# A change to a kernel

A Trainium2 kernel in raw Bass for eight cores. Each change is traced through the code before it is run; then its result is given, and at the end why.

## The inputs

From the reference program:

~~~python
kernel_name = 'mk_xattn_ffn_d4_seqx_r8_1b7636'
~~~

The reference program's inputs, by name, type and shape, before any split over the cores:

~~~text
x: float32 [8, 128, 128]
ctx_1024: float32 [8, 128, 128]
L0_xattn_in_proj_w: float32 [384, 128]
L0_xattn_in_proj_b: float32 [384]
L0_xattn_out_w: float32 [128, 128]
L0_xattn_out_b: float32 [128]
L0_ffn_ln_gamma: float32 [128]
L0_ffn_ln_beta: float32 [128]
L0_ffn_abel_w: float32 [128, 128]
L0_ffn_abel_b: float32 [128]
L0_ffn_moe_gate_w: float32 [128, 8]
L0_ffn_moe_gate_b: float32 [8]
L0_ffn_ew1: float32 [8, 128, 256]
L0_ffn_eb1: float32 [8, 256]
L0_ffn_ew2: float32 [8, 256, 128]
L0_ffn_eb2: float32 [8, 128]
L0_ffn_gens: float32 [3, 128, 128]
L0_ffn_gc_w: float32 [256, 1]
L0_ffn_gc_b: float32 [1]
L1_xattn_Wq: float32 [128, 128]
L1_xattn_bq: float32 [128]
L1_xattn_Wk: float32 [128, 128]
L1_xattn_bk: float32 [128]
L1_xattn_Wv: float32 [128, 128]
L1_xattn_bv: float32 [128]
L1_xattn_Wo: float32 [128, 128]
L1_xattn_bo: float32 [128]
L1_xattn_w1: float32 [64, 3]
L1_xattn_b1: float32 [64]
L1_xattn_w2: float32 [64, 64]
L1_xattn_b2: float32 [64]
L1_xattn_w3: float32 [1, 64]
L1_xattn_b3: float32 [1]
L1_ffn_w1: float32 [8, 512, 128]
L1_ffn_w2: float32 [8, 128, 256]
L1_ffn_router_w: float32 [8, 128]
L2_xattn_Wq: float32 [128, 128]
L2_xattn_Wk: float32 [128, 128]
L2_xattn_Wv: float32 [128, 128]
L2_xattn_Wo: float32 [128, 128]
L2_ffn_w_gate: float32 [512, 128]
L2_ffn_w_up: float32 [512, 128]
L2_ffn_w_down: float32 [128, 512]
L3_xattn_Wq: float32 [128, 512]
L3_xattn_Wkv: float32 [128, 1024]
L3_xattn_null_kv: float32 [2, 64]
L3_xattn_ln_q_g: float32 [512]
L3_xattn_ln_q_b: float32 [512]
L3_xattn_ln_out_g: float32 [512]
L3_xattn_ln_out_b: float32 [512]
L3_xattn_Wout: float32 [512, 128]
L3_ffn_gate_w: float32 [128, 8]
L3_ffn_gate_b: float32 [8]
L3_ffn_w1: float32 [8, 128, 512]
L3_ffn_b1: float32 [8, 512]
L3_ffn_w2: float32 [8, 512, 128]
L3_ffn_b2: float32 [8, 128]
~~~

## The kernel

This version passes the check below. Parts that the changes do not touch are left out, as marked.

~~~python
import concourse.bass as bass
from concourse import mybir
from contextlib import ExitStack
CORES = 8
T, D = 128, 128
NH, HD = 16, 8
GR, HG = 4, 4
E = 8
EPS = 1e-5
NEG = -1.0e30
LOG_T_MIN, LOG_T_MAX = -2.302585092994046, 2.302585092994046
LN2 = 0.6931471805599453
LOG_SCALE = -1.5 * LN2
MAGIC = 1.5 * 2.0 ** 23
LH, LD = 8, 64
INNER = LH * LD
BLOCKS = INNER // 128
SQUARINGS = 4
ROOT = 177.0 ** 0.5
X3 = 2.0 / 3.0
X1, X2 = X3 * (1 + ROOT) / 88, X3 * (1 + ROOT) / 352
X4, X5 = (-271 + 29 * ROOT) / (315 * X3), 11 * (-1 + ROOT) / (1260 * X3)
X6, X7 = 11 * (-9 + ROOT) / (5040 * X3), (89 - ROOT) / (5040 * X3 ** 2)
Y2 = (857 - 58 * ROOT) / 630
CONST_COLS = dict(ident=128, iota8=8, mask4=4, ind16=16, causal_q=128, causal_k=128)
PARAM_COLS = dict(
# ... lines 27 to 33 left out
LOADS = [("l0_wq", "l0_bv"), ("l0_wo", "gc_b"), ("l1_wq", "l1_gate"), ("l2_wq", "null_v"), ("l2_wg", "l2_wd"),
         ("l3_wq", "l3_b2")]
ROW_COLS = dict(l0_bo=128, l1_bo=128, abel_b=128)
MOE_W = [(256, 256, 2), (512, 256, 0), (512, 512, 4)]
EXPERTS_PER_LOAD = 2
def places(cols):
    at, out = 0, {}
    for name, width in cols.items():
        out[name] = (at, width)
        at += width
    return out, at
CONST_AT, CONST_N = places(CONST_COLS)
PARAM_AT, PARAM_N = places(PARAM_COLS)
ROW_AT, ROW_N = places(ROW_COLS)
def build(nc, x_in, ctx_in, gens_in, consts_in, params_in, rows_in, moe0_in, moe1_in, moe2_in, out):
    fp32, bf16, u32 = mybir.dt.float32, mybir.dt.bfloat16, mybir.dt.uint32
    ALU, ACT, AX = mybir.AluOpType, mybir.ActivationFunctionType, mybir.AxisListType
    moe_in = [moe0_in, moe1_in, moe2_in]
    HG_SCALE = HD ** -0.5
    ctx = ExitStack()
    with ctx:
        def sb(name, shape, dt=fp32):
            return ctx.enter_context(nc.sbuf_tensor(name, shape, dt))
        def sem(name):
            return ctx.enter_context(nc.semaphore(name))
# ... lines 59 to 67 left out
        def experts_of(tile, m):
            return tile[:].rearrange("p (e n) -> p e n", n=sum(MOE_W[m]))
        def expert(m, e):
            if m == 2 and e >= E // 2:
                return experts_of(moe0, 2)[:, e - E // 2]
            return experts_of([moe0, moe1, moe2][m], m)[:, e]
# ... lines 74 to 77 left out
        def const(name):
            at, n = CONST_AT[name]
            return consts[:, at:at + n]
        def par(name, lo=0, n=None):
            at, width = PARAM_AT[name]
            return params[:, at + lo:at + (width if n is None else lo + n)]
        def row(name, lo=0, n=None):
            at, width = ROW_AT[name]
            return rows[:, at + lo:at + (width if n is None else lo + n)]
# ... lines 87 to 100 left out
        V = sb("V", [T, 3, D])
# ... lines 102 to 106 left out
        def head_columns(half, first):
            at = half * 8 * 128 + first
            return Vz[:, at:at + 8 * (128 + HD)].rearrange("p (h s) -> p h s", s=128 + HD)[:, :, 0:HD]
# ... lines 110 to 113 left out
        F = sb("F", [128, 3, NH])
# ... lines 115 to 133 left out
        RING = 4
# ... lines 135 to 161 left out
        km = sb("km", [128, 5, BLOCKS])
        blocks = lambda a: a.rearrange("p (j n) -> p j n", j=BLOCKS)
        qe, o3, qs, qeT, EkT, Ek, Bd = [late[:, INNER * k:INNER * (k + 1)] for k in range(3, 10)]
        qeT, EkT, Bd = blocks(qeT), blocks(EkT), blocks(Bd)
        nullpart = blocks(late[:, 10 * INNER:10 * INNER + BLOCKS * LD])
        qg = late[:, 0:2 * INNER].rearrange("p (k n) -> p k n", k=2)
        gwo, V3 = blocks(wr[:, 0]), wr[:, 1]
        Bs = gjunk[:].rearrange("p k (s n) -> p (k s) n", n=LD)
# ... lines 170 to 177 left out
        bank = [ctx.enter_context(nc.psum_tensor(f"bank{i}", [128, 512], fp32)) for i in range(8)]
# ... lines 179 to 183 left out
        ones_made, vz_made, caus_made, bd_made, ident_made, gamma_made, gwo_made = [sem(n) for n in (
            "ones_made", "vz_made", "caus_made", "bd_made", "ident_made", "gamma_made", "gwo_made")]
        dchain, pchain = sem("dchain"), sem("pchain")
        x_ready, mv_ready, xn_ready, xnT_ps, xnT_ready = [sem(n) for n in (
            "x_ready", "mv_ready", "xn_ready", "xnT_ps", "xnT_ready")]
        kv_ps, k_ready, km_ready, v_ready = [sem(n) for n in ("kv_ps", "k_ready", "km_ready", "v_ready")]
        q_ps, q_ready, s_ps, max_ready, st_ps, exp_ready, av_done, oT_ready, out_ps = [
            sem(n) for n in ("q_ps", "q_ready", "s_ps", "max_ready", "st_ps", "exp_ready", "av_done",
                             "oT_ready", "out_ps")]
        vz_ready, tanh_gate = sem("vz_ready"), sem("tanh_gate")
        negF_ready, w1_made, stat_ready, stat_half, feat_ready, mlp_ps, mlp_ready, logt_ready, tinv_ready, ein_ready = [sem(n) for n in (
            "negF_ready", "w1_made", "stat_ready", "stat_half", "feat_ready", "mlp_ps", "mlp_ready", "logt_ready", "tinv_ready", "ein_ready")]
        gen_ps, gen2_ready, lift_ready, mid_ready, pw_ready, sq_ps, sq_ready = [sem(n) for n in (
            "gen_ps", "gen2_ready", "lift_ready", "mid_ready", "pw_ready", "sq_ps", "sq_ready")]
        turn_ready = sem("turn_ready")
        high_summed, low_summed = sem("high_summed"), sem("low_summed")
        head_exp_ready, rstd_ps, rstd_row_ready, q_scaled = [sem(n) for n in (
            "head_exp_ready", "rstd_ps", "rstd_row_ready", "q_scaled")]
        centred_ready, late_ready = sem("centred_ready"), sem("late_ready")
        wgt_ready, wT_ps, wT_ready, bias_ps = [sem(n) for n in ("wgt_ready", "wT_ps", "wT_ready", "bias_ps")]
        acc_done = [sem(f"acc_done{m}") for m in range(3)]
        veps_ready, rstd_ready, ve3_ready, rs3_ready, neghalf_made = [sem(n) for n in (
            "veps_ready", "rstd_ready", "ve3_ready", "rs3_ready", "neghalf_made")]
        lg_ps, gap_ready, gap_done = sem("lg_ps"), sem("gap_ready"), sem("gap_done")
        up_ps, h_ready, down_ps = [[sem(f"{n}{m}") for m in range(3)]
                                               for n in ("up_ps", "h_ready", "down_ps")]
        abel_ps, abel_ready, xres_ready, y_ready, yT_ps, yT_ready, r_ps, gz_ready, tanh_ready = [sem(n) for n in (
            "abel_ps", "abel_ready", "xres_ready", "y_ready", "yT_ps", "yT_ready", "r_ps", "gz_ready",
            "tanh_ready")]
        wabs_ready, wtot_ps, wsc_ready, wq_ready = [sem(n) for n in ("wabs_ready", "wtot_ps", "wsc_ready", "wq_ready")]
        xq_ready, xqT_ps, xqT_ready, asc_ready, gu_ps, gate_ready, hq_ready, hqT_ps, hqT_ready, dn_ps = [sem(n) for n in (
            "xq_ready", "xqT_ps", "xqT_ready", "asc_ready", "gu_ps", "gate_ready", "hq_ready", "hqT_ps", "hqT_ready", "dn_ps")]
        kT3_ps, kmax_ready, ekT_ready, ek_ps, ek_ready, v3_ps, v3_ready, ctx_ps, bd_ready, null_ready, null_made = [
            sem(n) for n in ("kT3_ps", "kmax_ready", "ekT_ready", "ek_ps", "ek_ready", "v3_ps", "v3_ready", "ctx_ps",
                             "bd_ready", "null_ready", "null_made")]
        lno_ps, lno_ready, q3_ps, qs_ready, qe_ready, qeT_ps, qeT_ready, o3_ps, o3_ready, o3T_ps, o3T_ready, y3_ps = [sem(n) for n in (
            "lno_ps", "lno_ready", "q3_ps", "qs_ready", "qe_ready", "qeT_ps", "qeT_ready", "o3_ps", "o3_ready", "o3T_ps", "o3T_ready", "y3_ps")]
        block = ctx.enter_context(nc.Block())
        HALVES = [slice(0, INNER // 2), slice(INNER // 2, INNER)]
        HEAD_HALVES = [slice(0, LH // 2), slice(LH // 2, LH)]
        QET_BANKS, O3_BANKS, O3T_BANKS = [1, 0], [2, 4], [3, 1]
        SCALED = 2.0 ** -SQUARINGS
        FOURTH = X2 * SCALED ** 4
        idt6 = ident.unsqueeze(1).broadcast_to([128, 6, 128])
        def flat(a):
            return a.rearrange("p a g n -> p (a g) n")
        TURN = {0: 1, 1: 2, 2: 3, 3: 4, 4: 5, 6: 6, 7: 7}
        CHUNKS = [w2 // 128 for _, w2, _ in MOE_W]
        S_BANKS = [[0, 1, 2, 5], [0, 1, 2, 3], [0, 1, 2, 3]]
        UP_RING = [[0, 1], [0, 1, 5, 3], [0, 1, 2, 3]]
        DOWN_BANKS = [[2, 3, 2, 3, 2, 3, 2, 7], [6, 7, 2], [6, 7]]
        up_at = lambda m, e: bank[UP_RING[m][e % len(UP_RING[m])]]
        down_at = lambda m, e: bank[DOWN_BANKS[m][e % len(DOWN_BANKS[m])]][:, 0:D]
        AV_BANKS = [[2, 5], [2, 3], [1, 2]]
        av_at = lambda K, half: bank[AV_BANKS[K][half]][:, 0:T]
        OUT_BANKS = [3, 5, 5]
        out_of = lambda K: bank[OUT_BANKS[K]][:, 0:D]
        ST_BANKS = [[3, 4, 0, 1], [7, 5, 4, 0], [6, 7, 5, 4]]
        RSTD_BANKS = {2: 0, 3: 6, 4: 5, 7: 6}
        RSTD_ROWS = {2: 1, 3: 2, 4: 3, 7: 4}
        LAG = [2, 3, 2]
        LATE = 6
        @block.sync
        def _(sp):
            def load_params(n):
                first, last = LOADS[n]
                lo, hi = PARAM_AT[first][0], sum(PARAM_AT[last])
                sp.dma_start(params[:, lo:hi], params_in[:, lo:hi]).then_inc(params_loaded[n], 16)
            def load_experts(m):
                for i in range(E // EXPERTS_PER_LOAD):
                    e = slice(EXPERTS_PER_LOAD * i, EXPERTS_PER_LOAD * (i + 1))
                    place, to = experts_of([moe0, moe1, moe2][m], m), e
                    if m == 2 and i >= E // EXPERTS_PER_LOAD // 2:
                        sp.wait_ge(down_ps[0], E)
                        place, to = experts_of(moe0, 2), slice(e.start - E // 2, e.stop - E // 2)
                    sp.dma_start(place[:, to, :], moe_in[m][:, e, :]).then_inc(moe_loaded[m][i], 16)
# ... lines 260 to 279 left out
        def _(pool):
            steps = [0]
            def link(ins):
                steps[0] += 1
                ins.then_inc(pchain, 1)
                pool.wait_ge(pchain, steps[0])
            def deviation(n):
                pool.wait_ge(veps_ready, n + 1 if n < 6 else n)
                nc.gpsimd.tensor_tensor(rstd[:, n:n + 1], veps[:, n:n + 1], neghalf[:], ALU.pow).then_inc(rstd_ready, 1)
            def deviation3(k):
                pool.wait_ge(ve3_ready, k + 1)
                nc.gpsimd.tensor_tensor(rs3[:, k:k + 1], ve3[:, k:k + 1], neghalf[:], ALU.pow).then_inc(rs3_ready, 1)
            nc.gpsimd.memset(ones[:], 1.0).then_inc(ones_made, 1)
            nc.gpsimd.memset(neghalf[:], -0.5).then_inc(neghalf_made, 1)
            nc.gpsimd.memset(log_gain[:], -LN2 - LOG_SCALE).then_inc(ones_made, 1)
            nc.gpsimd.memset(Vz[:], 0.0).then_inc(vz_made, 1)
            pool.wait_ge(vz_made, 1)
            for half in range(2):
                nc.gpsimd.memset(head_columns(half, 64 * (1 - half)), 1.0).then_inc(vz_made, 1)
            def value_columns(K):
                pool.wait_ge(v_ready, K + 1)
                if K:
                    pool.wait_ge(av_done, 2 * K)
                for half in range(2):
                    last = nc.gpsimd.tensor_copy(head_columns(half, 64 * half),
                                                 V[:, K, 64 * half:64 * half + 64].rearrange("p (h d) -> p h d", d=HD))
                last.then_inc(vz_ready, 1)
            def head_keys(K):
                pool.wait_ge(k_ready, K + 1)
                pool.wait_ge(st_ps, GR * K)
                in_group(Km[:], kT[:, K]).then_inc(km_ready, 1)
            def in_group(dst, src):
                return nc.gpsimd.tensor_tensor(dst.rearrange("p (s t) -> p s t", s=HG), src.unsqueeze(1).broadcast_to([D, HG, T]),
                                               const("mask4").unsqueeze(2).broadcast_to([D, HG, T]), ALU.mult)
            def weight_quant(k):
                w = par(("l2_wg", "l2_wu", "l2_wd")[k])
                link(nc.gpsimd.tensor_scalar(wr[:, 0], w, wsc[:, 1, k:k + 1], MAGIC, ALU.mult, ALU.add))
                link(nc.gpsimd.tensor_scalar(wr[:, 1], wr[:, 0], MAGIC, 1.0, ALU.subtract, ALU.min))
                nc.gpsimd.tensor_scalar(wq[:, k, :], wr[:, 1], -1.0, None, ALU.max).then_inc(wq_ready, 1)
                pool.wait_ge(wq_ready, k + 1)
            pool.wait_ge(neghalf_made, 1)
            deviation(0)
            pool.wait_ge(consts_loaded, 16)
            pool.wait_ge(gens_loaded, 16)
            link(nc.gpsimd.tensor_scalar(flat(scaled), flat(gen), X5 / X4 * SCALED, 0.0, ALU.mult, ALU.add))
            link(nc.gpsimd.tensor_tensor(flat(high), flat(scaled), idt6, ALU.add))
            value_columns(0)
            pool.wait_ge(gen2_ready, 2)
            link(nc.gpsimd.tensor_scalar(flat(scaled), flat(gen2), X6 / X4 * SCALED ** 2, 0.0, ALU.mult, ALU.add))
            link(nc.gpsimd.tensor_tensor(flat(high), flat(scaled), flat(high), ALU.add))
            nc.gpsimd.tensor_scalar(flat(scaled), flat(gen), SCALED, 0.0, ALU.mult, ALU.add).then_inc(high_summed, 1)
            pool.wait_ge(high_summed, 1)
            link(nc.gpsimd.tensor_tensor(flat(pw), flat(scaled), idt6, ALU.add))
            link(nc.gpsimd.tensor_scalar(flat(scaled), flat(gen2), Y2 * SCALED ** 2, 0.0, ALU.mult, ALU.add))
            nc.gpsimd.tensor_tensor(flat(pw), flat(scaled), flat(pw), ALU.add).then_inc(low_summed, 1)
            pool.wait_ge(params_loaded[1], 16)
            nc.gpsimd.tensor_scalar(gammac[:], par("ln_gamma"), (1.0 + EPS) ** -0.5, None, ALU.mult).then_inc(gamma_made, 1)
            deviation(1)
            pool.wait_ge(mv_ready, 1)
            pool.wait_ge(x_ready, 1)
            link(nc.gpsimd.tensor_tensor(rstd[:, 8:9], veps[:, 8:9], neghalf[:], ALU.pow))
            link(nc.gpsimd.tensor_scalar(xres[:, 0], x[:], mv[:, 1, 0:1], rstd[:, 8:9], ALU.subtract, ALU.mult))
            link(nc.gpsimd.tensor_tensor(xres[:, 1], xres[:, 0], x[:], ALU.add))
            value_columns(1)
            pool.wait_ge(abel_ready, 1)
            nc.gpsimd.tensor_scalar(abel[:, 1], abel[:, 0], 0.5, None, ALU.mult).then_inc(xres_ready, 1)
            pool.wait_ge(xres_ready, 1)
            nc.gpsimd.tensor_tensor(xres[:, 2], xres[:, 1], abel[:, 1], ALU.add).then_inc(xres_ready, 1)
            pool.wait_ge(masks_loaded, 16)
            nc.gpsimd.tensor_copy(causq[:], const("causal_q"))
            nc.gpsimd.tensor_copy(causk[:], const("causal_k")).then_inc(caus_made, 1)
            head_keys(1)
            pool.wait_ge(params_loaded[2], 16)
            for a, gain in enumerate((1.0 / (T * T), -1.0 / T, 1.0 / ((T - 1) * T))):
                nc.gpsimd.tensor_scalar(w1f[:, a], par("t_w1", 64 * a, 64), gain, None, ALU.mult).then_inc(w1_made, 1)
            nc.gpsimd.tensor_scalar(bqs[:], par("l1_bq"), HG_SCALE, None, ALU.mult).then_inc(w1_made, 1)
            deviation(2)
            pool.wait_ge(sq_ready, SQUARINGS + 2)
            nc.gpsimd.memset(Bd, 0.0).then_inc(bd_made, 1)
            pool.wait_ge(null_ready, 1)
            nc.gpsimd.tensor_tensor(nullpart, km[:, 3].unsqueeze(2).broadcast_to([128, BLOCKS, LD]),
                                    par("null_v").unsqueeze(1).broadcast_to([128, BLOCKS, LD]), ALU.mult).then_inc(null_made, 1)
            deviation(3)
            value_columns(2)
            head_keys(2)
            deviation(4)
            pool.wait_ge(q_ready, 3)
            pool.wait_ge(wsc_ready, 1)
            weight_quant(0)
            weight_quant(1)
            deviation(5)
            weight_quant(2)
            pool.wait_ge(params_loaded[5], 16)
            nc.gpsimd.tensor_tensor(gwo, par("l3_wo").rearrange("p (j d) -> p j d", j=BLOCKS),
                                    par("lno_g").unsqueeze(2).broadcast_to([128, BLOCKS, D]), ALU.mult).then_inc(gwo_made, 1)
            deviation3(0)
            deviation3(1)
            deviation(7)
        @block.scalar
        def _(act):
            copy = lambda dst, src: nc.scalar.activation(dst, src, ACT.Copy)
            def norm_turned(n):
                act.wait_ge(xnT_ps, TURN[n])
                src = bank[4][:, xnT_at]
                if n in (3, 7):
                    copy(rstd_row[:], src).then_inc(centred_ready, 1)
                else:
                    copy(xnT[:, n], src).then_inc(xnT_ready, 1)
            def keys_values(K, ps):
                act.wait_ge(kv_ps, K + 1)
# ... lines 390 to 393 left out
                if K == 2:
                    copy(kT[:, K], bank[ps][:, 0:128]).then_inc(k_ready, 1)
                elif K == 1:
                    nc.scalar.activation(kT[:, K], bank[ps][:, 0:128], ACT.Identity, bias=par(f"l{K}_bk"),
# ... lines 398 to 402 left out
            def values_copied(K, ps):
                copy(V[:, K], bank[ps][:, 128:256]).then_inc(v_ready, 1)
            def attention(K):
                if K != 1:
# ... lines 407 to 410 left out
                if K:
                    act.wait_ge(rstd_ps, RSTD_ROWS[2 * K])
                    copy(rstd_row[:], bank[RSTD_BANKS[2 * K]][:, 0:T]).then_inc(rstd_row_ready, 1)
                else:
                    act.wait_ge(q_ps, 1)
                if K == 1:
# ... lines 417 to 439 left out
                    act.wait_ge(ones_made, 2)
                    act.wait_ge(st_ps, 2 * GR)
                    nc.scalar.activation(tinv[:], logt[:], ACT.Exp, scale=-1.0, bias=log_gain[:]).then_inc(tinv_ready, 1)
                    act.wait_ge(tinv_ready, 1)
                    for h in range(HG):
                        nc.scalar.activation(Ex[:, T * h:T * (h + 1)], bank[ST_BANKS[1][0]][:, T * h:T * (h + 1)], ACT.Exp,
                                             scale=tinv[:, h:h + 1]).then_inc(head_exp_ready, 1)
                    for r in range(1, GR):
                        cols = slice(HG * T * r, HG * T * (r + 1))
                        act.wait_ge(ein_ready, r)
                        last = nc.scalar.activation(Ex[:, cols], Ein[:, cols], ACT.Exp)
                        last.then_inc(exp_ready, 2 if r == 1 else 1)
                else:
                    if K == 0:
                        nc.scalar.activation(qT[:, 0], src, ACT.Identity, bias=par("l0_bq")).then_inc(q_ready, 1)
                        values_copied(0, 3)
                        for a in range(2):
                            act.wait_ge(gen_ps, a + 1)
                            copy(gen2[:, a], bank[6 + a][:, 0:384].rearrange("p (g n) -> p g n", g=3)).then_inc(gen2_ready, 1)
                    for r in range(GR):
                        act.wait_ge(st_ps, GR * K + r + 1)
                        if K and r == 0:
                            act.wait_ge(av_done, 2 * K)
                        nc.scalar.activation(Ex[:, HG * T * r:HG * T * (r + 1)], bank[ST_BANKS[K][r]][:], ACT.Exp,
                                             scale=HG_SCALE).then_inc(exp_ready, 1)
                    if K == 0:
                        act.preload_act_table(ACT.Gelu)
            def squared_half(k, a):
                act.wait_ge(sq_ps, 2 * k + a + 1)
                return copy(pws[(k + 1) % 2][:, a], bank[6 + a][:, 0:384].rearrange("p (g n) -> p g n", g=3))
            def linear_keys():
                act.wait_ge(kmax_ready, 3)
                for j in range(BLOCKS):
                    nc.scalar.activation(EkT[:, j], bank[6][:, T * j:T * (j + 1)], ACT.Exp, bias=km[:, 1, j:j + 1],
                                         accum_out=km[:, 2, j:j + 1])
                nc.scalar.activation(km[:, 3], km[:, 0], ACT.Exp).then_inc(ekT_ready, 1)
            def experts(m):
                if m:
                    norm_turned([1, 3, 7][m])
                def router():
                    act.wait_ge(gap_ready, m + 1)
                    if m == 1:
                        nc.scalar.activation(pr[:], lg[:, 1], ACT.Exp, bias=sm[:, 1, 0:1],
                                             accum_out=sm[:, 1, 1:2]).then_inc(gap_done, 1)
                    else:
                        nc.scalar.activation(sm[:, m, 1:2], sm[:, m, 0:1], ACT.Tanh, scale=0.5).then_inc(gap_done, 1)
                if m == 0:
                    router()
                    act.wait_ge(abel_ps, 1)
                    nc.scalar.activation(abel[:, 0], bank[5][:, 0:128], ACT.Gelu).then_inc(abel_ready, 1)
                for e in range(E):
                    if m != 1 and e == 3:
                        act.wait_ge(wT_ps, 1 if m == 0 else 2)
                        if m == 0:
                            copy(late_wgt[:], bank[4][:, 0:2 * T])
                        copy(wT[:], bank[4][0:E, oT_at]).then_inc(wT_ready, 1)
                    src = up_at(m, e)
                    act.wait_ge(up_ps[m], e + 1)
                    if e >= RING:
                        act.wait_ge(down_ps[m], e - RING + 1)
                    if m == 1:
                        nc.scalar.activation(hg[:, e % RING], src[:, 0:256], ACT.Tanh, scale=0.5).then_inc(tanh_gate, 1)
                    else:
                        bias_at = sum(MOE_W[m][:2])
                        for c in range(CHUNKS[m]):
                            last = nc.scalar.activation(hs[:, e % RING, 128 * c:128 * (c + 1)], src[:, 128 * c:128 * (c + 1)],
                                                        ACT.Gelu, bias=expert(m, e)[:, bias_at + c:bias_at + c + 1])
                        last.then_inc(h_ready[m], 1)
                    if m == 0 and e == 0:
                        squared_half(1, 0).then_inc(turn_ready, 1)
                    if m == 0 and e == 1:
                        squared_half(1, 1).then_inc(sq_ready, 1)
                    if m and e == 0:
                        router()
                    if m == 1 and 2 <= e < 5:
                        act.wait_ge(params_loaded[4], 16)
                        nc.scalar.activation([qs, qe, o3][e - 2], par(("l2_wg", "l2_wu", "l2_wd")[e - 2]), ACT.Abs,
                                             accum_out=wabs[:, e - 2:e - 1]).then_inc(wabs_ready, 1)
                if m == 0:
                    act.wait_ge(yT_ps, 1)
                    copy(yT[:], bank[4][:, xnT_at]).then_inc(yT_ready, 1)
                    act.wait_ge(gz_ready, 2)
                    nc.scalar.activation(gz[:, 3:4], gz[:, 2:3], ACT.Tanh).then_inc(tanh_ready, 1)
                    act.preload_act_table(ACT.Exp)
            def bit_ffn():
                act.preload_act_table(ACT.Silu)
                act.wait_ge(gu_ps, 1)
                act.wait_ge(asc_ready, 1)
                for c in HALVES:
                    nc.scalar.activation(hgate[:, c], bank[0][:, c], ACT.Silu, scale=asc[:, 4:5]).then_inc(gate_ready, 1)
                act.preload_act_table(ACT.Exp)
            def linear_attention():
                norm_turned(6)
                act.wait_ge(lno_ps, 1)
                copy(lno, bank[6][:, 0:256].rearrange("p (k n) -> p k n", k=2)).then_inc(lno_ready, 1)
                for i, c in enumerate(HALVES):
                    act.wait_ge(qs_ready, i + 1)
                    nc.scalar.activation(qe[:, c], qs[:, c], ACT.Exp).then_inc(qe_ready, 1)
                for i, c in enumerate(HALVES):
                    act.wait_ge(qeT_ps, i + 1)
                    copy(qeT.rearrange("p j t -> p (j t)")[:, c], bank[QET_BANKS[i]][:, c]).then_inc(qeT_ready, 1)
                for i, c in enumerate(HALVES):
                    act.wait_ge(o3T_ps, i + 1)
                    copy(o3T.rearrange("p j t -> p (j t)")[:, c], bank[O3T_BANKS[i]][:, c]).then_inc(o3T_ready, 1)
                act.preload_act_table(ACT.Gelu)
            act.preload_act_table(ACT.Exp)
# ... lines 546 to 549 left out
            experts(0)
            act.wait_ge(v3_ps, 1)
            copy(V3, bank[7][:]).then_inc(v3_ready, 1)
            attention(1)
            experts(1)
# ... lines 555 to 559 left out
        def _(dve):
            steps = [0]
            def link(ins):
                steps[0] += 1
                ins.then_inc(dchain, 1)
                dve.wait_ge(dchain, steps[0])
            def signal(ins):
                steps[0] += 1
                ins.then_inc(dchain, 1)
                return steps[0]
            mask = const("mask4").unsqueeze(2).broadcast_to([128, HG, T])
            def layer_norm(n):
                src = out_of(n // 2) if n in (1, 3, 5) else x[:]
                link(nc.vector.bn_stats(bn[:], src))
                link(nc.vector.bn_aggr(mv[:, n], bn[:]))
                if n == 6:
                    nc.vector.tensor_scalar(xn[:, n], x[:], mv[:, n, 0:1], None, ALU.subtract).then_inc(xn_ready, 1)
                    link(nc.vector.tensor_scalar(ve3[:, 2:3], mv[:, n, 1:2], EPS, EPS, ALU.add, ALU.mult))
                    return
                shift = EPS ** 2 / (1.0 + EPS) if n == 1 else EPS
                nc.vector.tensor_scalar(veps[:, n:n + 1], mv[:, n, 1:2], shift, None, ALU.add).then_inc(veps_ready, 1)
                if n == 1:
                    nc.vector.tensor_scalar(veps[:, 8:9], mv[:, 1, 1:2], EPS, None, ALU.add).then_inc(mv_ready, 1)
                    residual(0)
                    series_sum(1)
                if n in (2, 3, 4, 5, 7):
                    nc.vector.tensor_scalar(xn[:, n], src, mv[:, n, 0:1], None, ALU.subtract).then_inc(xn_ready, 1)
                    if n == 3:
                        residual(1)
                    if n in (3, 7):
                        dve.wait_ge(rstd_ps, RSTD_ROWS[n])
                        dve.wait_ge(centred_ready, 1 if n == 3 else 2)
                        nc.vector.tensor_tensor(xnT[:, n], rstd_row[:], bank[RSTD_BANKS[n]][:, 0:T],
                                                ALU.mult).then_inc(xnT_ready, 1)
                    return
                dve.wait_ge(rstd_ready, n + 1 if n < 6 else n)
                nc.vector.tensor_scalar(xn[:, n], src, mv[:, n, 0:1], rstd[:, n:n + 1], ALU.subtract,
                                        ALU.mult).then_inc(xn_ready, 1)
            def series_fourth():
                dve.wait_ge(gens_loaded, 16)
                dve.wait_ge(gen2_ready, 2)
                nc.vector.scalar_tensor_tensor(flat(lift), flat(gen), X1 / (X2 * SCALED), flat(gen2), ALU.mult,
                                               ALU.add).then_inc(lift_ready, 1)
            def halves(ps):
                return [(a, bank[ps + a][:, 0:384].rearrange("p (g n) -> p g n", g=3)) for a in range(2)]
            def series_eighth():
                dve.wait_ge(gen_ps, 3)
                dve.wait_ge(high_summed, 1)
                for a, fourth in halves(6):
                    nc.vector.scalar_tensor_tensor(mid[:, a], gen2[:, a], X3 * SCALED ** 2 / FOURTH, fourth, ALU.mult, ALU.add)
                    last = nc.vector.scalar_tensor_tensor(high[:, a], fourth, X7 / X4 * FOURTH, high[:, a], ALU.mult, ALU.add)
                last.then_inc(mid_ready, 1)
            def series_sum(a):
                dve.wait_ge(gen_ps, 4 + a)
                dve.wait_ge(low_summed, 1)
                nc.vector.scalar_tensor_tensor(pw[:, a], bank[6 + a][:, 0:384].rearrange("p (g n) -> p g n", g=3), X4 * FOURTH,
                                               pw[:, a], ALU.mult, ALU.add).then_inc(pw_ready, 1)
# ... lines 617 to 629 left out
            def rotation_step(k):
                dve.wait_ge(sq_ps, 2 * SQUARINGS + k)
                nc.vector.tensor_copy([rot23, rot][k][:, 0:D], bank[6][:, 0:128]).then_inc(sq_ready, 1)
                if k == 1:
                    dve.wait_ge(sq_ready, SQUARINGS + 2)
                    nc.vector.scalar_tensor_tensor(gjunk[:, 1], rot[:, 0:D], 1.0, par("gc_m"), ALU.mult, ALU.mult,
                                                   accum_out=rot[:, D:D + 1]).then_inc(sq_ready, 1)
# ... lines 637 to 676 left out
            def residual(K):
                sums[0] += 1
                nc.vector.tensor_copy(x[:], out_of(K)).then_inc(x_ready, 1)
            def link_x(ins):
                sums[0] += 1
                ins.then_inc(x_ready, 1)
                dve.wait_ge(x_ready, sums[0])
            sums = [0]
            def masked_keys():
                dve.wait_ge(params_loaded[0], 16)
                dve.wait_ge(k_ready, 1)
                nc.vector.tensor_tensor(Km[:].rearrange("p (s t) -> p s t", s=HG), kT[:, 0].unsqueeze(1).broadcast_to([D, HG, T]),
                                        mask, ALU.mult).then_inc(km_ready, 1)
            def statistics():
                def squares(first, end):
                    dve.wait_ge(stat_half, 1) if end == NH - 2 else dve.wait_ge(stat_ready, (end - 1) // HG + 1)
                    for h in range(first, end):
                        e = Ein[:, T * h:T * (h + 1)]
                        last = nc.vector.scalar_tensor_tensor(Ex[:, T * h:T * (h + 1)], e, 1.0, e, ALU.mult, ALU.mult,
                                                              accum_out=zsum[:, 1, h:h + 1])
                    return last
# ... lines 698 to 700 left out
                def maxima(r):
                    dve.wait_ge(s_ps, GR + r + 1)
                    nc.vector.tensor_reduce(negF[:, HG * r:HG * (r + 1)], bank[S_BANKS[1][r]][:].rearrange("p (s t) -> p s t", t=T),
                                            AX.X, ALU.max, negate=True).then_inc(negF_ready, 1)
# ... lines 705 to 719 left out
                linear_sums()
                dve.wait_ge(ek_ps, 1)
                nc.vector.tensor_copy(Ek, bank[6][:]).then_inc(ek_ready, 1)
                dve.wait_ge(mlp_ps, 3)
                nc.vector.tensor_scalar(logt[:], bank[3][:, 0:NH], LOG_T_MIN, LOG_T_MAX, ALU.max,
                                        ALU.min).then_inc(logt_ready, 1)
                dve.wait_ge(tinv_ready, 1)
                for r in range(1, GR):
                    dve.wait_ge(st_ps, GR + r + 1)
                    nc.vector.tensor_tensor(Ein[:, HG * T * r:HG * T * (r + 1)].rearrange("p (s t) -> p s t", s=HG),
                                            bank[ST_BANKS[1][r]][:].rearrange("p (s t) -> p s t", s=HG),
                                            tinv[:, HG * r:HG * (r + 1)].unsqueeze(2).broadcast_to([128, HG, T]),
                                            ALU.mult).then_inc(ein_ready, 1)
                linear_context()
            def linear_key_maxima():
                dve.wait_ge(kT3_ps, 1)
                dve.wait_ge(params_loaded[3], 16)
                nc.vector.tensor_reduce(km[:, 0], bank[6][:].rearrange("p (j t) -> p j t", j=BLOCKS), AX.X,
                                        ALU.max).then_inc(kmax_ready, 1)
            def linear_key_shift():
                dve.wait_ge(kmax_ready, 1)
                link(nc.vector.tensor_tensor(km[:, 0], km[:, 0], par("null_k"), ALU.max))
                nc.vector.tensor_scalar(km[:, 1], km[:, 0], -1.0, None, ALU.mult).then_inc(kmax_ready, 1)
                dve.wait_ge(kmax_ready, 2)
                nc.vector.tensor_tensor(km[:, 0], par("null_k"), km[:, 1], ALU.add).then_inc(kmax_ready, 1)
            def linear_sums():
                dve.wait_ge(ekT_ready, 1)
                link(nc.vector.tensor_tensor(km[:, 2], km[:, 2], km[:, 3], ALU.add))
                link(nc.vector.reciprocal(km[:, 4], km[:, 2]))
                nc.vector.tensor_scalar(km[:, 4], km[:, 4], 8.0, None, ALU.mult).then_inc(null_ready, 1)
            def linear_context():
                dve.wait_ge(ctx_ps, 1)
                dve.wait_ge(null_made, 1)
                dve.wait_ge(bd_made, 1)
                for s in range(2):
                    rr = slice(64 * s, 64 * s + 64)
                    last = nc.vector.tensor_tensor(Bs[rr], bank[6][rr].rearrange("p (j e) -> p j e", j=BLOCKS)[:, :, rr],
                                                   nullpart[rr], ALU.add)
                link(last)
                for s in range(2):
                    rr = slice(64 * s, 64 * s + 64)
                    last = nc.vector.tensor_tensor(Bd[rr, :, rr], Bs[rr],
                                                   km[rr, 4].unsqueeze(2).broadcast_to([64, BLOCKS, LD]), ALU.mult)
                last.then_inc(bd_ready, 1)
            def experts(m):
                layer_norm([1, 3, 7][m])
                if m == 0:
                    dve.wait_ge(xnT_ps, TURN[1])
                    dve.wait_ge(gamma_made, 1)
                    nc.vector.tensor_scalar(xnT[:, 1], bank[4][:, xnT_at], gammac[:], par("ln_beta"), ALU.mult,
                                            ALU.add).then_inc(xnT_ready, 1)
                gate_scores(m)
                lag = LAG[1]
                if m == 1:
                    for t in range(2):
                        gated_first(t)
# ... lines 776 to 835 left out
            def gated_first(t):
                src = up_at(1, t)
                dve.wait_ge(tanh_gate, t + 1)
                if t >= RING:
                    dve.wait_ge(down_ps[1], t - RING + 1)
                gates[t] = signal(nc.vector.scalar_tensor_tensor(hg[:, t % RING], hg[:, t % RING], 1.0, src[:, 0:256], ALU.add,
                                                                 ALU.mult))
            def gated(t):
                dve.wait_ge(dchain, gates[t])
                nc.vector.tensor_tensor(hs[:, t % RING, 0:256], up_at(1, t)[:, 256:512], hg[:, t % RING], ALU.mult)\
                    .then_inc(h_ready[1], 1)
            gates = {}
            def gate_scores(m):
                dve.wait_ge(lg_ps, m + 1)
                src = bank[4][:, lg_at]
                s = sm[:, m]
                if m == 1:
                    link(nc.vector.tensor_copy(lg[:, 1], src))
                    nc.vector.tensor_reduce(s[:, 0:1], lg[:, 1], AX.X, ALU.max, negate=True).then_inc(gap_ready, 1)
                else:
                    link(nc.vector.tensor_tensor(lg[:, m], src, par("l0_gate_b" if m == 0 else "l3_gate_b"), ALU.add))
                    link(nc.vector.max(mx[:, m], lg[:, m]))
                    nc.vector.tensor_tensor(s[:, 0:1], mx[:, m, 1:2], mx[:, m, 0:1], ALU.subtract).then_inc(gap_ready, 1)
            def top_softmax(m, first, second):
                weights, inverse, total = lg[:, m], sm[:, m, 2:3], sm[:, m, 1:2]
                dve.wait_ge(gap_done, m + 1)
                inverted = signal(nc.vector.reciprocal(inverse, total))
                first()
                dve.wait_ge(dchain, inverted)
                halved = signal(nc.vector.tensor_scalar(weights, pr[:], inverse, 0.5, ALU.mult, ALU.mult))
                second()
                dve.wait_ge(dchain, halved)
                link(nc.vector.max(mx[:, m], weights))
# ... lines 869 to 888 left out
            def wgt_step(ins, m):
                ins.then_inc(wgt_ready, 1)
                dve.wait_ge(wgt_ready, m + 1)
            def weight_scales():
                dve.wait_ge(wtot_ps, 1)
                link(nc.vector.tensor_scalar(wsc[:, 0], bank[4][:, 0:3], 1.0 / (D * 512), 1e-5, ALU.mult, ALU.max))
                nc.vector.reciprocal(wsc[:, 1], wsc[:, 0]).then_inc(wsc_ready, 1)
            def quant_scales(sc, guard):
                link(nc.vector.tensor_scalar(sc[:, 1:2], sc[:, 0:1], guard, 1.0 / 127.0, ALU.max, ALU.mult))
                link(nc.vector.reciprocal(sc[:, 2:3], sc[:, 1:2]))
# ... lines 899 to 931 left out
            def linear_attention():
# ... lines 933 to 960 left out
                for i, h in enumerate(HEAD_HALVES):
                    dve.wait_ge(o3_ps, i + 1)
                    nc.vector.tensor_tensor(heads(o3)[:, h], heads(bank[O3_BANKS[i]][:])[:, h],
                                            qh[:, 2, h].unsqueeze(2).broadcast_to([T, LH // 2, LD]), ALU.mult).then_inc(o3_ready, 1)
                dve.wait_ge(o3_ready, 2)
                link(nc.vector.bn_stats(bn3[:, 1], o3))
# ... lines 967 to 986 left out
        def _(pe):
            mm = nc.tensor.matmul
            def keys_values(K, ps):
                wk, wv = par(f"l{K}_wk"), par(f"l{K}_wv")
                if K == 0:
                    pe.wait_ge(ctx_loaded, 16)
                    pe.wait_ge(params_loaded[0], 16)
                mm(bank[ps][:, 0:128], wk, ctxT[:], start=True, stop=True)
                mm(bank[ps][:, 128:256], ctxT[:], wv, start=True, stop=True).then_inc(kv_ps, 1)
            def turn_norm(n):
                pe.wait_ge(xn_ready, n + 1)
                nc.tensor.transpose(bank[4][:, xnT_at], xn[:, n], ident).then_inc(xnT_ps, 1)
            def scale_row(n):
                pe.wait_ge(rstd_ready, n + 1 if n < 6 else n)
                mm(bank[RSTD_BANKS[n]][:, 0:T], rstd[:, n:n + 1].broadcast_to([T, D]), ident, start=True,
                   stop=True).then_inc(rstd_ps, 1)
            def attention(K):
# ... lines 1004 to 1020 left out
                def scores(r):
                    rr = slice(32 * r, 32 * r + 32)
                    dst = bank[S_BANKS[K][r]]
                    mm(dst[:], qT[rr, K // 2], Km[rr], start=K < 2, stop=True).then_inc(s_ps, 1)
                def scores_turned(*groups):
                    for s in range(HG):
                        cols = slice(T * s, T * (s + 1))
                        for r in groups:
                            rr = slice(32 * r, 32 * r + 32)
                            mm(bank[ST_BANKS[K][r]][:, cols], Km[rr, cols], qT[rr, K // 2], start=K < 2 and s == 0,
                               stop=True, skip_group_check=True)
                def less_maxima(r):
                    if K == 1:
                        pe.wait_ge(negF_ready, r + 1)
                    else:
                        pe.wait_ge(max_ready, GR * (K // 2) + r + 1)
                    dst = bank[ST_BANKS[K][r]]
                    for s in range(HG):
                        h = HG * r + s
                        shift, unit = (negF[:, h:h + 1], ident) if K == 1 else (negmb[:, K // 2, h:h + 1], identb[:])
                        last = mm(dst[:, T * s:T * (s + 1)], shift.broadcast_to([T, T]), unit,
                                  start=False, stop=True, skip_group_check=True)
                    last.then_inc(st_ps, 1)
# ... lines 1044 to 1058 left out
                if K == 1:
                    for r in range(GR):
                        scores(r)
                    scores_turned(0, 1, 2)
                    pe.wait_ge(ekT_ready, 1)
                    for j in range(BLOCKS):
                        last = nc.tensor.transpose(bank[6][:, 128 * j:128 * (j + 1)], EkT[:, j], ident)
                    last.then_inc(ek_ps, 1)
                    less_maxima(0)
                    pe.wait_ge(stat_ready, 1)
# ... lines 1069 to 1088 left out
                    mm(bank[3][:, 0:NH], par("t_w3")[0:64], tmlp[:, 1], start=False, stop=True).then_inc(mlp_ps, 1)
                    pe.wait_ge(ek_ready, 1)
                    pe.wait_ge(v3_ready, 1)
                    for j in range(BLOCKS):
                        cols = slice(128 * j, 128 * (j + 1))
                        last = mm(bank[6][:, cols], Ek[:, cols], V3[:, cols], start=True, stop=True)
                    last.then_inc(ctx_ps, 1)
                    for r in range(GR):
                        values(r)
# ... lines 1098 to 1144 left out
            def causal(r):
                mm(bank[S_BANKS[2][r]][:], identb[:], causq[:].unsqueeze(1).broadcast_to([128, HG, T]), start=True, stop=False)
            def causal_turned(r):
                mm(bank[ST_BANKS[2][r]][:], identb[:], causk[:].unsqueeze(1).broadcast_to([128, HG, T]), start=True, stop=True)
            def keep_clock(n, ps=7):
                for _ in range(n):
                    mm(bank[ps][:, 0:128], ones[:], ones[:], start=True, stop=True)
            def linear_keys():
                pe.wait_ge(params_loaded[3], 16)
                for j in range(BLOCKS):
                    last = mm(bank[6][:, T * j:T * (j + 1)], par("l3_wk", 128 * j, 128), ctxT[:], start=True, stop=True)
                last.then_inc(kT3_ps, 1)
            def linear_values():
                pe.wait_ge(params_loaded[3], 16)
                mm(bank[7][:], ctxT[:], par("l3_wv"), start=True, stop=True).then_inc(v3_ps, 1)
            def product_half(left, right, ps, a):
                for k in range(3):
                    last = mm(bank[ps + a][:, 128 * k:128 * k + 128], left[:, 1 - a, k, :], right[:, a, k, :], start=True,
                              stop=True)
                return last
            def product(left, right, ps):
                product_half(left, right, ps, 0)
                return product_half(left, right, ps, 1)
# ... lines 1168 to 1181 left out
            def turned(k):
                pe.wait_ge(turn_ready, k)
                for i in range(3):
                    last = nc.tensor.transpose(bank[7][:, 128 * i:128 * (i + 1)], pws[(k + 1) % 2][:, 0, i, :], ident)
                last.then_inc(sq_ps, 1)
            def rotation_step(k):
                pe.wait_ge(sq_ready, SQUARINGS + k)
                mm(bank[6][:, 0:128], pw[:, 1, 1 - k, :], pw[:, 0, 2, :] if k == 0 else rot23[:], start=True,
                   stop=True).then_inc(sq_ps, 1)
            def experts(m):
                n = [1, 3, 7][m]
                turn_norm(n)
                if m:
                    scale_row(n)
                    keep_clock(1)
                else:
                    squaring(0, (1,))
                pe.wait_ge(xnT_ready, TURN[n])
                w1 = MOE_W[m][0]
                def router():
                    mm(bank[4][:, lg_at], xnT[:, n], par(["l0_gate", "l1_gate", "l3_gate"][m]), start=True,
                       stop=True).then_inc(lg_ps, 1)
                if m == 0:
                    router()
                    mm(bank[5][:, 0:128], ones[0:1, 0:T], row("abel_b"), start=True, stop=False)
                    mm(bank[5][:, 0:128], xnT[:, n], par("abel_w"), start=False, stop=True).then_inc(abel_ps, 1)
                def up(e):
                    ring = len(UP_RING[m])
                    if e % EXPERTS_PER_LOAD == 0:
                        pe.wait_ge(moe_loaded[m][e // EXPERTS_PER_LOAD], 16)
                    if e >= ring:
                        pe.wait_ge(h_ready[m], e - ring + 1)
                    for c in range(w1 // 128):
                        cols = slice(128 * c, 128 * (c + 1))
                        last = mm(up_at(m, e)[:, cols], expert(m, e)[:, cols], xnT[:, n], start=True, stop=True)
                    last.then_inc(up_ps[m], 1)
# ... lines 1218 to 1231 left out
                def router_turned():
                    pe.wait_ge(wgt_ready, m + 1)
                    if m == 0:
                        pe.wait_ge(abel_ready, 1)
                        for i in range(2):
                            mm(bank[4][:, T * i:T * (i + 1)], wgt[:, 0, LATE + i:LATE + i + 1].broadcast_to([T, D]), ident,
                               start=True, stop=True)
                    nc.tensor.transpose(bank[4][0:E, oT_at], wgt[:, m], ident).then_inc(wT_ps, 1)
                def second_biases():
                    pe.wait_ge(wT_ready, 1 if m == 0 else 2)
                    mm(bank[5][:, 0:D], wT[:], par("l0_b2" if m == 0 else "l3_b2")[0:E], start=True, stop=True).then_inc(bias_ps, 1)
# ... lines 1243 to 1291 left out
            def linear_attention():
# ... lines 1293 to 1298 left out
                pe.wait_ge(gwo_made, 1)
                for j in range(BLOCKS):
                    mm(bank[6][:, 0:128], par("lno_b", j, 1).broadcast_to([128, T]), par("l3_wo", 128 * j, 128),
                       start=j == 0, stop=j == BLOCKS - 1)
                for j in range(BLOCKS):
                    last = mm(bank[6][:, 128:256], ones[:], gwo[:, j], start=j == 0, stop=j == BLOCKS - 1, skip_group_check=True)
                last.then_inc(lno_ps, 1)
                keep_clock(9)
                for j in range(BLOCKS):
                    cols = slice(128 * j, 128 * (j + 1))
                    pe.wait_ge(qe_ready, j // 2 + 1)
                    turned = nc.tensor.transpose(bank[QET_BANKS[j // 2]][:, cols], qe[:, cols], ident)
                    if j % 2:
                        turned.then_inc(qeT_ps, 1)
                keep_clock(1)
                pe.wait_ge(bd_ready, 1)
                for j in range(BLOCKS):
                    pe.wait_ge(qeT_ready, j // 2 + 1)
                    last = mm(bank[O3_BANKS[j // 2]][:, 128 * j:128 * (j + 1)], qeT[:, j], Bd[:, j], start=True, stop=True)
                    if j % 2:
                        last.then_inc(o3_ps, 1)
                keep_clock(1)
                for j in range(BLOCKS):
                    cols = slice(128 * j, 128 * (j + 1))
                    pe.wait_ge(o3_ready, j // 2 + 1)
                    turned = nc.tensor.transpose(bank[O3T_BANKS[j // 2]][:, cols], o3[:, cols], ident)
                    if j % 2:
                        turned.then_inc(o3T_ps, 1)
                keep_clock(1)
                for j in range(BLOCKS):
                    pe.wait_ge(o3T_ready, j // 2 + 1)
                    last = mm(bank[5][:, 0:128], o3T[:, j], gwo[:, j], start=j == 0, stop=j == BLOCKS - 1)
                last.then_inc(y3_ps, 1)
            pe.wait_ge(ones_made, 1)
# ... lines 1333 to 1360 left out
def kernel(**inputs):
# ... lines 1362 to 1365 left out
    def col(v):
        v = np.reshape(v, (-1,))
        if v.shape[0] < 128:
            v = np.concatenate([v, np.zeros((128 - v.shape[0],), v.dtype)])
        return np.reshape(v, (-1, 128)).T
    def wide(v, k=128):
        return np.broadcast_to(np.reshape(v, (1, -1)), (k, v.size))
    def pad(a):
        return np.concatenate([a, np.zeros((128 - a.shape[0], a.shape[1]), a.dtype)])
    def chunks(a):
        return np.concatenate(np.split(a, a.shape[0] // 128), axis=1)
# ... lines 1377 to 1414 left out
    def first(w1):
        return w1.transpose(1, 0, 2)
    def second(w2):
        e, h, d = w2.shape
        return w2.reshape(e, h // 128, 128, d).transpose(2, 0, 1, 3).reshape(128, e, h // 128 * d)
    def first_bias(b1):
        return b1.reshape(b1.shape[0], -1, 128).transpose(2, 0, 1)
# ... lines 1422 to 1432 left out
    args = [nc.dram_tensor(k, a.shape, mybir.dt.from_np(a.dtype), kind="ExternalInput").ap() for k, a in in_maps[0].items()]
    args.append(nc.dram_tensor("out", (T, D), mybir.dt.float32, kind="ExternalOutput").ap())
# ... lines 1435 to 1438 left out
~~~

## The check

Each version is built for the chip and then run in the instruction-level simulator with its race detector on. The run must end, and the outputs must be finite and agree with the reference within bounds. A version can fail by a data race, a semaphore race, a deadlock, NaN or inf, wrong values, a read of memory that it has not written, or a refusal by the build. The simulator fills memory that was never written with NaN and refuses most reads of bytes that still belong to an earlier tile.

## Change 1, to the kernel above

~~~diff
--- before.py
+++ after.py
@@ -213,8 +213,8 @@
         wabs_ready, wtot_ps, wsc_ready, wq_ready = [sem(n) for n in ("wabs_ready", "wtot_ps", "wsc_ready", "wq_ready")]
         xq_ready, xqT_ps, xqT_ready, asc_ready, gu_ps, gate_ready, hq_ready, hqT_ps, hqT_ready, dn_ps = [sem(n) for n in (
             "xq_ready", "xqT_ps", "xqT_ready", "asc_ready", "gu_ps", "gate_ready", "hq_ready", "hqT_ps", "hqT_ready", "dn_ps")]
-        kT3_ps, kmax_ready, ekT_ready, ek_ps, ek_ready, v3_ps, v3_ready, ctx_ps, bd_ready, null_ready, null_made = [
-            sem(n) for n in ("kT3_ps", "kmax_ready", "ekT_ready", "ek_ps", "ek_ready", "v3_ps", "v3_ready", "ctx_ps",
+        kT3_ps, kmax_ready, ekT_ready, ek_ps, ek_ready, v3_ps, v3_ready, ctx_ps, ctx_copied, bd_ready, null_ready, null_made = [
+            sem(n) for n in ("kT3_ps", "kmax_ready", "ekT_ready", "ek_ps", "ek_ready", "v3_ps", "v3_ready", "ctx_ps", "ctx_copied",
                              "bd_ready", "null_ready", "null_made")]
         lno_ps, lno_ready, q3_ps, qs_ready, qe_ready, qeT_ps, qeT_ready, o3_ps, o3_ready, o3T_ps, o3T_ready, y3_ps = [sem(n) for n in (
             "lno_ps", "lno_ready", "q3_ps", "qs_ready", "qe_ready", "qeT_ps", "qeT_ready", "o3_ps", "o3_ready", "o3T_ps", "o3T_ready", "y3_ps")]
@@ -317,6 +317,16 @@
                 link(nc.gpsimd.tensor_scalar(wr[:, 1], wr[:, 0], MAGIC, 1.0, ALU.subtract, ALU.min))
                 nc.gpsimd.tensor_scalar(wq[:, k, :], wr[:, 1], -1.0, None, ALU.max).then_inc(wq_ready, 1)
                 pool.wait_ge(wq_ready, k + 1)
+            def linear_context():
+                pool.wait_ge(ctx_copied, 2)
+                pool.wait_ge(null_made, 1)
+                pool.wait_ge(bd_made, 1)
+                link(nc.gpsimd.tensor_tensor(Bs, Bs, nullpart, ALU.add))
+                for s in range(2):
+                    rr = slice(64 * s, 64 * s + 64)
+                    nc.gpsimd.tensor_tensor(Bd[rr, :, rr], Bs[rr], km[rr, 4].unsqueeze(2).broadcast_to([64, BLOCKS, LD]),
+                                            ALU.mult).then_inc(bd_ready, 1)
+                pool.wait_ge(bd_ready, 2)
             pool.wait_ge(neghalf_made, 1)
             deviation(0)
             pool.wait_ge(consts_loaded, 16)
@@ -362,6 +372,7 @@
             deviation(3)
             value_columns(2)
             head_keys(2)
+            linear_context()
             deviation(4)
             pool.wait_ge(q_ready, 3)
             pool.wait_ge(wsc_ready, 1)
@@ -449,6 +460,10 @@
                         act.wait_ge(ein_ready, r)
                         last = nc.scalar.activation(Ex[:, cols], Ein[:, cols], ACT.Exp)
                         last.then_inc(exp_ready, 2 if r == 1 else 1)
+                    act.wait_ge(ctx_ps, 1)
+                    for s in range(2):
+                        rr = slice(64 * s, 64 * s + 64)
+                        copy(Bs[rr], bank[6][rr].rearrange("p (j e) -> p j e", j=BLOCKS)[:, :, rr]).then_inc(ctx_copied, 1)
                 else:
                     if K == 0:
                         nc.scalar.activation(qT[:, 0], src, ACT.Identity, bias=par("l0_bq")).then_inc(q_ready, 1)
@@ -730,7 +745,6 @@
                                             bank[ST_BANKS[1][r]][:].rearrange("p (s t) -> p s t", s=HG),
                                             tinv[:, HG * r:HG * (r + 1)].unsqueeze(2).broadcast_to([128, HG, T]),
                                             ALU.mult).then_inc(ein_ready, 1)
-                linear_context()
             def linear_key_maxima():
                 dve.wait_ge(kT3_ps, 1)
                 dve.wait_ge(params_loaded[3], 16)
@@ -747,20 +761,6 @@
                 link(nc.vector.tensor_tensor(km[:, 2], km[:, 2], km[:, 3], ALU.add))
                 link(nc.vector.reciprocal(km[:, 4], km[:, 2]))
                 nc.vector.tensor_scalar(km[:, 4], km[:, 4], 8.0, None, ALU.mult).then_inc(null_ready, 1)
-            def linear_context():
-                dve.wait_ge(ctx_ps, 1)
-                dve.wait_ge(null_made, 1)
-                dve.wait_ge(bd_made, 1)
-                for s in range(2):
-                    rr = slice(64 * s, 64 * s + 64)
-                    last = nc.vector.tensor_tensor(Bs[rr], bank[6][rr].rearrange("p (j e) -> p j e", j=BLOCKS)[:, :, rr],
-                                                   nullpart[rr], ALU.add)
-                link(last)
-                for s in range(2):
-                    rr = slice(64 * s, 64 * s + 64)
-                    last = nc.vector.tensor_tensor(Bd[rr, :, rr], Bs[rr],
-                                                   km[rr, 4].unsqueeze(2).broadcast_to([64, BLOCKS, LD]), ALU.mult)
-                last.then_inc(bd_ready, 1)
             def experts(m):
                 layer_norm([1, 3, 7][m])
                 if m == 0:
@@ -1311,7 +1311,7 @@
                     if j % 2:
                         turned.then_inc(qeT_ps, 1)
                 keep_clock(1)
-                pe.wait_ge(bd_ready, 1)
+                pe.wait_ge(bd_ready, 2)
                 for j in range(BLOCKS):
                     pe.wait_ge(qeT_ready, j // 2 + 1)
                     last = mm(bank[O3_BANKS[j // 2]][:, 128 * j:128 * (j + 1)], qeT[:, j], Bd[:, j], start=True, stop=True)
~~~

### Trace

1. The hunks, in the diff's order.
- Semaphores: `ctx_copied` is added to both the name list and the string list.
- Pool: a new `linear_context()` waits for `ctx_copied` 2, `null_made` 1 and `bd_made` 1. It adds `nullpart` into `Bs` in place and writes two diagonal halves of `Bd`, with `bd_ready` +1 each.
- Pool order: the call stands after `head_keys(2)` and before `deviation(4)`.
- Scalar: after the `Ex` exponentials of K == 1 it waits `ctx_ps` 1. It then copies two partition halves of bank 6 into `Bs`, with `ctx_copied` +1 each.
- Vector: the call and the definition of `linear_context` are removed, together with its waits on `ctx_ps`, `null_made` and `bd_made` and its reads of bank 6.
- Tensor: `linear_attention` waits for `bd_ready` 2 instead of 1.

2. Names and counts. Both lists hold twelve entries in the same order: `ctx_ps, ctx_copied, bd_ready, null_ready, null_made`. The scalar loop raises `ctx_copied` to 1 for s=0 and 2 for s=1, and Pool waits for 2. Pool raises `bd_ready` to 1 and 2, and Tensor waits for 2. Counts agree.

3. Operands. Do the new instructions suit their engines? Scalar reads PSUM bank 6, partitions 0:64 and 64:128, as fp32, and writes SBUF. The view is `[64, 4, 64]` on both sides: bank columns 128*j + 0..63 for s=0 and 128*j + 64..127 for s=1. `Bs` is `gjunk` viewed as `[128, 4, 64]`. Pool takes only `Bs`, `nullpart`, `km` and `Bd`, all in SBUF, so its lack of a PSUM port is not touched. In each Pool operation the inputs start on the same partition. Legal.

4. Who writes what Pool reads? `Bs` rows 0:64 and 64:128 come from the two scalar copies, covered by `ctx_copied` 2. `nullpart` is covered by `null_made` 1. The zeros in `Bd` come from Pool's memset, covered by `bd_made` 1. `km[:, 4]` is written with `.then_inc(null_ready, 1)`, and Pool passed `pool.wait_ge(null_ready, 1)` earlier in its own stream. The in-place add goes through `link`, which waits for `pchain` before the multiplies read `Bs`. Every byte is written before its read.

5. Can it deadlock? Scalar waits for `ctx_ps`. Tensor issues the context matmuls after `ek_ready` and `v3_ready`. `ek_ready` comes from Vector after `linear_sums`, which needs only `ekT_ready`; `v3_ready` comes from Scalar before `attention(1)`. Tensor then does `values(r)` after the context matmuls, so `ctx_ps` does not depend on anything Scalar does after its new wait. Pool's call comes late, and the copies need nothing from Pool that follows it. No cycle appears in the printed lines.

6. Writing `Bs` on Scalar: is it ordered after Vector's write of `gjunk[:, 1]` in `rotation_step(1)`? That write increments `sq_ready`. Scalar waits `ein_ready` up to 3 before the copies, and those increments come from Vector in `statistics`. Where `rotation_step` is called is left out, as are other uses of `gjunk`, so this place stays open and carries no weight.

7. Bank 6 after the context. Before the change Vector read bank 6 and only afterwards, on its own FIFO queue, ran `layer_norm(3)`. Its `veps_ready` and `xn_ready` therefore carried the end of that read to Pool and Tensor. Who writes bank 6 next? `RSTD_BANKS = {2: 0, 3: 6, 4: 5, 7: 6}`, so `scale_row(3)` in Tensor's `experts(1)` writes `bank[6][:, 0:T]` on all 128 partitions. That is columns 0 to 127, which overlap the scalar reads at j=0: columns 0:64 for rows 0:64 and 64:128 for rows 64:128.

8. What does `scale_row(3)` wait for? `turn_norm(3)` waits `xn_ready` 4, a Vector increment. `scale_row` waits `rstd_ready` 4, from Pool's `deviation(3)`, which waits `veps_ready` 4, a Vector increment from `layer_norm(3)`. Is any of these after the scalar copies? Pool's wait on `ctx_copied` stands after `deviation(3)`, `value_columns(2)` and `head_keys(2)`, so `rstd_ready` 4 does not carry it.

9. Does Vector learn of the copies before `layer_norm(3)`? Its source is `out_of(1)`, the attention output. Scalar's last contribution on that path is the r=3 exponential with `exp_ready`, issued before the copies. The rest is values, the turned head output, and the output product. The consumer of `av_done` that raises `oT_ready` is in a left-out part, but the printed scalar stream has nothing between the copies and `norm_turned(3)`: `attention(1)` ends with the K == 1 branch and `experts(1)` follows directly. A scalar copy of the values product cannot stand in lines before the exponentials that feed that product. So that path carries no scalar increment later than the copies.

10. Does Scalar's next increment close it? `norm_turned(3)` waits `xnT_ps` 3 and then raises `centred_ready`. Tensor does not wait for that between `turn_norm(3)` and `scale_row(3)`; it is awaited by Vector, after `rstd_ps` from the very matmul in question. `h_ready[1]`, which follows `tanh_gate`, orders only the later down products in bank 6. The only increment of the copies, `ctx_copied`, is awaited by Pool alone and too late.

11. So Scalar's reads of bank 6 and Tensor's write of bank 6 in `scale_row(3)` are unordered. The Trainium skill's PSUM page says two engines on one bank and quadrant need semaphore ordering, a read against a Tensor write included. The usual time distance, with the attention output and norm in between, is no ordering.

12. The remaining place: Pool's late read of `Bs` against later uses of `gjunk` by Vector. Those lines are left out; nothing is claimed. The final wait `bd_ready` 2 does order `Bd` before the o3 products.

13. Weighing. Operands, counts and the wait graph hold in the printed lines. The lost edge from the bank 6 read to `scale_row(3)` is structural and present on every schedule, though the numbers would probably still be right. The forecast is that the race detector reports an unordered access on PSUM bank 6.

Verdict before the run: it fails with a data race (chance of passing: 14 in 100).

### Result

The version failed with a data race.

~~~text
PsumBankConflict: PSUM bank conflict (core 0): PE WRITE(bank6) and the earlier Activation READ(bank6) both use PSUM bank 6, partitions 0-31, and nothing orders them: the earlier instruction is Activation instruction #75 and engine PE is only synchronized with Activation instructions through #74.
Prior Instruction I-334 : ACT Activation wait:S[ctx_ps]>=1 out=[dt.float32@gjunk_set:[[256, 64], [1, 256]]] in=[dt.float32@bank6_set:[[512, 64], [128, 4], [1, 64]], 0, 1, 0] func=ActivationFunctionType.Copy  update:S[ctx_copied]++1
Current Instruction I-1322 :  PE Matmult wait:S[rstd_ready]>=4 out=[dt.float32@bank6_set:[[512, 128], [1, 128]]] in=[dt.float32@consts_set:[[412, 128], [1, 128]], dt.float32@rstd_set+3:[[9, 128], [0, 128]]] start_tensor_calc=True stop_tensor_calc=True tile_size=(128, 128) tile_position=(0, 0)  update:S[rstd_ps]++1
~~~

## Trying a fix

Steps 7 to 11 found this. Activation #75 is the first `Bs` copy, raising `ctx_copied`; I-1322 is `scale_row(3)`, released by `rstd_ready` 4. Tensor must see both copies, so `ctx_copied` 2 is awaited before that matmul, the next printed bank 6 writer.

~~~diff
--- before.py
+++ after.py
@@ -999,4 +999,6 @@
             def scale_row(n):
                 pe.wait_ge(rstd_ready, n + 1 if n < 6 else n)
+                if n == 3:
+                    pe.wait_ge(ctx_copied, 2)
                 mm(bank[RSTD_BANKS[n]][:, 0:T], rstd[:, n:n + 1].broadcast_to([T, D]), ident, start=True,
                    stop=True).then_inc(rstd_ps, 1)
~~~

Count 2 comes only after both partition halves of bank 6 have been read, and later Tensor writes follow in queue order. No deadlock is expected: the copies need `ctx_ps` and earlier work, all issued before this wait. The remaining risk is a hidden second race, on `gjunk`, which Pool now reads late, or on bank 6 in left-out lines. That risk looks moderate to small. Chance of passing: 83 in 100.

The patched version passed the check.

The pass confirms that the added wait orders the bank 6 accesses without a deadlock, and that the checker finds no race on `gjunk`; the patched version was not run on a chip. This cures the fault. Both counts are needed, since the matmul writes all 128 partitions. Tensor gives up starting that matmul, and all queued behind it, before the copies end. A Vector wait before `layer_norm(3)` is another place, untried.

## Why change 1 failed

The rule comes from the Trainium skill's PSUM page: accesses of two engines to one bank and quadrant need a semaphore between them, a read against a Tensor write included. Before the change, Vector's own `link(last)` ended the bank 6 reads before `layer_norm(3)` signalled. A chip could be harmed if the accesses overlap: that page reports `PSUM_COLLISION` and wrong reads, and a late copy would find columns already overwritten.

The trace in hindsight. The forecast was right, by the true cause. Steps 7 and 8 decided it.

Step 10 has a false number: "waits `xnT_ps` 3". `norm_turned(3)` waits for `TURN[3]`, which is 4. The argument does not depend on it.

Step 9 rested partly on left-out attention lines; the message settles that doubt with its "through #74". The pass of the patched version answers for the checker the doubts of steps 6 and 12 about `gjunk`, whose ordering lines are left out. Step 13's remark that the numbers would probably be right was not tested.

To carry over. When a PSUM read moves to another engine, find the next accesses to that bank and quadrant by any other engine, here a Tensor write, and check that their waits carry the new reader's completion, directly or through a chain of semaphores. Order inherited from the old engine's queue does not move with the read.
